# A change to a kernel

A Trainium2 kernel in raw Bass. Each change is traced through the code before it is run; then its result is given, and at the end why.

## The inputs

The reference program's inputs, by name, type and shape:

~~~text
x: float32 [4, 64, 256, 256]
L0_conv_z: float32 [1, 256, 33]
L0_conv_Xw1: float32 [33, 64]
L0_conv_Xb1: float32 [64]
L0_conv_Xw2: float32 [64, 64]
L0_conv_Xb2: float32 [64]
L0_conv_Xw3: float32 [64, 64]
L0_conv_Xb3: float32 [64]
L0_conv_Xwo: float32 [64, 64]
L0_conv_Xfreq: float32 [1, 64]
L0_conv_Yw1: float32 [33, 64]
L0_conv_Yb1: float32 [64]
L0_conv_Yw2: float32 [64, 64]
L0_conv_Yb2: float32 [64]
L0_conv_Yw3: float32 [64, 64]
L0_conv_Yb3: float32 [64]
L0_conv_Ywo: float32 [64, 64]
L0_conv_Yfreq: float32 [1, 64]
L0_conv_bias: float32 [64]
~~~

## The kernel

This version passes the check below.

~~~python
import math
from contextlib import ExitStack
import concourse.bass as bass
from concourse import mybir
F32 = mybir.dt.float32
F32R = mybir.dt.float32r
I32 = mybir.dt.int32
ALU = mybir.AluOpType
ACT = mybir.ActivationFunctionType
AX_X = mybir.AxisListType.X
P = 128
B, C, S = 4, 64, 256
EMB, ORDER = 33, 64
HB = S // P
IMG = HB * S
STRIDE = 9
GROUPS = -(-S // STRIDE)
N_SAMPLES = -(-(B * S * S) // STRIDE)
EPS = 0.01
N_ITER = 5
GLEN = S + P
MAGIC = 1.5 * 2.0 ** 23
TWO_PI = 2 * math.pi
PI_HI = 6.28125
PI_MID = math.floor((TWO_PI - PI_HI) * 2.0 ** 21) / 2.0 ** 21
PI_LO = TWO_PI - PI_HI - PI_MID
PI_BELOW = 3.1415925
MIN_DEC = -math.log(0.01) / 1.5
MAX_DEC = -math.log(0.01) / 0.3
SWEEPS = 2
PER = B // SWEEPS
UNITS = SWEEPS * C
LAST = UNITS - 1
BLOCKS = PER * HB
XW = BLOCKS * S
GW = GROUPS * STRIDE
ZROWS = BLOCKS * GROUPS // 2
ZW = 2 * C + 1
X_SLOTS, T_SLOTS, H_SLOTS = 5, 3, 3
ROWS = P // 2
TROWS = 2
TW = TROWS * XW
SWEEP_TILES = ROWS // TROWS
TILES = SWEEPS * SWEEP_TILES
KEPT = 14
PIECES = 2
O_SLOTS = 4
MASK_COLS = 288
def conv_whiten(nc, x, first, hidden, columns, bias, out):
    g_dram = nc.dram_tensor("filters", [2 * C, GLEN], F32, kind="Internal").ap()
    y_dram = nc.dram_tensor("convolved", [SWEEPS * P, ROWS * XW], F32, kind="Internal").ap()
    with ExitStack() as ctx:
        def sb(name, shape, dt=F32):
            return ctx.enter_context(nc.sbuf_tensor(name, shape, dt))
        def sem(name):
            return ctx.enter_context(nc.semaphore(name))
        kept = sb("kept", [P, KEPT * TW])
        rounded = sb("rounded", [P, 14 * 2 * S], F32R)
        def rounded_at(k, n):
            return rounded[:, k * 2 * S:(k + 1) * 2 * S].rearrange("p (f n) -> p f n", n=n)
        t_hi = [rounded_at(k, S) for k in range(T_SLOTS)]
        t_lo = [rounded_at(3 + k, S) for k in range(T_SLOTS)]
        x_hi = [rounded_at(6 + k, S) for k in range(2)]
        x_lo = [rounded_at(8 + k, S) for k in range(2)]
        v_hi = [rounded_at(10 + k, S) for k in range(2)]
        v_lo = [rounded_at(12 + k, S) for k in range(2)]
        plain = sb("plain", [P, T_SLOTS * 2 * P + 2 * 2 * S + H_SLOTS * 2 * S])
        t_f32 = [plain[:, k * 2 * P:(k + 1) * 2 * P].rearrange("p (f n) -> p f n", n=P) for k in range(T_SLOTS)]
        at = T_SLOTS * 2 * P
        v_f32 = [plain[:, at + k * 2 * S:at + (k + 1) * 2 * S].rearrange("p (f n) -> p f n", n=S) for k in range(2)]
        at += 2 * 2 * S
        hankel = [plain[:, at + k * 2 * S:at + (k + 1) * 2 * S].rearrange("p (f n) -> p f n", n=S)
                  for k in range(H_SLOTS)]
        x_all = sb("x_all", [P, X_SLOTS * XW])
        x_sb = [x_all[:, k * XW:(k + 1) * XW] for k in range(X_SLOTS)]
        y_all = sb("y_all", [P, 2 * XW])
        y_sb = [y_all[:, k * XW:(k + 1) * XW] for k in range(2)]
        masked_all = sb("masked_all", [P, 2 * BLOCKS * GW])
        masked = [masked_all[:, k * BLOCKS * GW:(k + 1) * BLOCKS * GW].rearrange("p (i w) -> p i w", w=GW)
                  for k in range(2)]
        z_all = sb("z_all", [P, ZROWS * ZW])
        z_sb = z_all[:, :].rearrange("p (r m) -> p r m", m=ZW)
        mask = sb("mask", [P, MASK_COLS])
        bias_sb = sb("bias_sb", [P, C])
        ident = sb("ident", [P, P])
        sums, sums_first = sb("sums", [P, C + 1]), sb("sums_first", [P, C + 1])
        small = sb("small", [P, 8])
        col = sb("col", [P, 4])
        chan_i, chan, rate = sb("chan_i", [P, 1], I32), sb("chan", [P, 1]), sb("rate", [P, 1])
        arg, turns, hid, pos_f, pos, decay = (kept[:, k * S:(k + 1) * S] for k in range(6))
        pos_i = pos_f.bitcast(I32)
        filt = kept[:, 6 * S:6 * S + GLEN]
        first_sb = kept[0:EMB, 8 * S:8 * S + 2 * ORDER + S]
        w_sb = kept[:, 10 * S:10 * S + 3 * P].rearrange("p (l n) -> p l n", l=3)
        index, idx, near = (kept[:, 12 * S + k * MASK_COLS:12 * S + (k + 1) * MASK_COLS] for k in range(3))
        o_cols = (O_SLOTS - 1) * TW
        cov, sq, tm, dmat, ym0, ym1, zm0, zm1 = (z_all[:, o_cols + k * P:o_cols + (k + 1) * P] for k in range(8))
        ym, zm = (ym0, ym1), (zm0, zm1)
        ident15, ident_eps, halves, twice = (x_sb[X_SLOTS - 1][:, k * P:(k + 1) * P] for k in range(4))
        t_in = [kept[:, k * TW:(k + 1) * TW] for k in range(KEPT)]
        t_in += [rounded[:, k * TW:(k + 1) * TW].bitcast(F32) for k in range(3)] + [plain[:, 0:TW]]
        after_v = len(t_in)
        t_in += [x_all[:, k * TW:(k + 1) * TW] for k in range(2)]
        after_y = len(t_in)
        t_in += [y_all[:, 0:TW]]
        slots = len(t_in)
        t_out = [z_all[:, k * TW:(k + 1) * TW] for k in range(O_SLOTS - 1)] + [masked_all[:, 0:TW]]
        ps = ctx.enter_context(nc.psum_tensor("ps", [P, 8, S * 2], F32))
        ps_v = [ps[:, 2 * k:2 * k + 2, :] for k in range(2)]
        ps_y = [ps[:, 4 + 2 * k:6 + 2 * k, :] for k in range(2)]
        params_loaded, bias_loaded, w_zeroed = sem("params_loaded"), sem("bias_loaded"), sem("w_zeroed")
        pool_step, ident_ready = sem("pool_step"), sem("ident_ready")
        index_ready, mask_ready = sem("index_ready"), sem("mask_ready")
        pos_ready, f_mm, f_dve, f_sin = sem("pos_ready"), sem("f_mm"), sem("f_dve"), sem("f_sin")
        filt_zeroed, rate_ready = sem("filt_zeroed"), sem("rate_ready")
        decay_ready, filt_ready, filt_stored = sem("decay_ready"), sem("filt_ready"), sem("filt_stored")
        x_loaded = [sem(f"x_loaded{k}") for k in range(X_SLOTS)]
        hankel_loaded = [sem(f"hankel_loaded{k}") for k in range(H_SLOTS)]
        flipped, t_lo_done = sem("flipped"), sem("t_lo_done")
        x_hi_done, x_lo_done = sem("x_hi_done"), sem("x_lo_done")
        v_mm, v_hi_done, v_lo_done = sem("v_mm"), sem("v_hi_done"), sem("v_lo_done")
        y_mm, y_half_mm, y_done, y_half_done = sem("y_mm"), sem("y_half_mm"), sem("y_done"), sem("y_half_done")
        masked_done, z_done, z_last_done = sem("masked_done"), sem("z_done"), sem("z_last_done")
        y_stored = [sem(f"y_stored{k}") for k in range(2)]
        kept_loaded = sem("kept_loaded")
        cov_mm, cov_out = sem("cov_mm"), sem("cov_out")
        n_mm, n_dve, n_act = sem("n_mm"), sem("n_dve"), sem("n_act")
        sums_ready, d_ready = sem("sums_ready"), sem("d_ready")
        t_loaded = [sem(f"t_loaded{k}") for k in range(slots)]
        t_mm = [sem(f"t_mm{u}") for u in range(2)]
        t_act, t_dve = sem("t_act"), sem("t_dve")
        t_stored = [sem(f"t_stored{k}") for k in range(O_SLOTS)]
        def wait(eng, s, value):
            if value > 0:
                eng.wait_ge(s, value)
        def bank(t, u):
            return (t % 2) * 4 + 2 * u
        def row_block(slot, h):
            return x_sb[slot].rearrange("p (b h w) -> p b h w", b=PER, h=HB)[:, :, h, :]
        def z_of(c):
            return z_sb[:, :, 0:2 * C].rearrange("p r (j c) -> p r j c", j=2)[:, :, :, c]
        def grouped(k, lo, hi):
            return masked[k][:, lo:hi, :].rearrange("p i w -> p (i w)").rearrange("p (r j u) -> p r j u", j=2, u=STRIDE)
        def by_image(flat):
            return flat.rearrange("p (b h w) -> p b h w", h=HB, w=S)
        def mask_of(sweep, b, n):
            return bass.AP(tensor=mask, offset=7 * (PER * sweep + b), ap=[[MASK_COLS, P], [7, n], [8, HB], [1, S]])
        def masked_of(k, b, n):
            return masked[k].rearrange("p (b h) w -> p b h w", h=HB)[:, b:b + n, :, 0:S]
        half = [slice(b * IMG, (b + 1) * IMG) for b in range(PER)]
        last_y, last_x = LAST % 2, LAST % X_SLOTS
        block = ctx.enter_context(nc.Block())
        @block.sync
        def _(sp):
            sp.dma_start(first_sb, first).then_inc(params_loaded, 16)
            sp.dma_start(col[:], columns).then_inc(params_loaded, 16)
            sp.wait_ge(w_zeroed, 1)
            for k in range(2):
                h = slice(k * ORDER, (k + 1) * ORDER)
                sp.dma_start(w_sb[h, :, h], hidden[h, :].rearrange("p (l n) -> p l n", l=3)
                             ).then_inc(params_loaded, 16)
            def load_x(q):
                if q >= UNITS:
                    return
                wait(sp, y_done, q - X_SLOTS + 1)
                sp.dma_start(x_sb[q % X_SLOTS], x[q]).then_inc(x_loaded[q % X_SLOTS], 16)
            def load_hankel(q):
                if q >= UNITS:
                    return
                k = q % H_SLOTS
                wait(sp, flipped, q - H_SLOTS + 1)
                wait(sp, t_lo_done, q - H_SLOTS + 1)
                src = bass.AP(tensor=g_dram.tensor, offset=(q % C) * GLEN, ap=[[1, P], [C * GLEN, 2], [1, S]])
                sp.dma_start(hankel[k], src).then_inc(hankel_loaded[k], 16)
            def store_y(q):
                if q < 0:
                    return
                k = q % 2
                wait(sp, y_done, q + 1)
                for h in range(2):
                    dst = bass.AP(tensor=y_dram.tensor, offset=((q // C) * P + h * C + q % C) * ROWS * XW,
                                  ap=[[XW, ROWS], [1, XW]])
                    sp.dma_start(dst, y_sb[k][h * ROWS:(h + 1) * ROWS, :]).then_inc(y_stored[k], 16)
            def tile_in(t, lo, hi):
                sweep, rows = t // SWEEP_TILES, t % SWEEP_TILES
                return bass.AP(tensor=y_dram.tensor, offset=sweep * P * ROWS * XW + rows * TW + lo,
                               ap=[[ROWS * XW, P], [1, hi - lo]])
            def load_kept(q):
                n = (q - (C + 4)) // 2
                if q % 2 or not 0 <= n < KEPT * PIECES:
                    return
                w = TW // PIECES
                lo = n % PIECES * w
                for k in range(2):
                    sp.wait_ge(y_stored[k], 32 * (C // 2))
                sp.dma_start(kept[:, n * w:(n + 1) * w], tile_in(n // PIECES, lo, lo + w)).then_inc(kept_loaded, 16)
            for q in range(4):
                load_x(q)
            sp.dma_start(bias_sb[:], bias.to_broadcast([P, C])).then_inc(bias_loaded, 16)
            sp.wait_ge(filt_ready, 1)
            sp.dma_start(g_dram, filt).then_inc(filt_stored, 16)
            sp.wait_ge(filt_stored, 16)
            for q in range(5):
                load_hankel(q)
            for q in range(UNITS):
                load_x(q + 4)
                store_y(q - 1)
                load_hankel(q + 5)
                load_kept(q)
            def load_tile(t):
                sp.dma_start(t_in[t % slots], tile_in(t, 0, TW)).then_inc(t_loaded[t % slots], 16)
            def store_tile(t):
                sp.dma_start(out[t], t_out[t % O_SLOTS]).then_inc(t_stored[t % O_SLOTS], 16)
            sp.wait_ge(y_mm, UNITS)
            for t in range(KEPT, after_v):
                load_tile(t)
            store_y(LAST)
            for t in range(after_v, after_y):
                load_tile(t)
            for k in range(2):
                sp.wait_ge(y_stored[k], 32 * (UNITS // 2))
            sp.wait_ge(masked_done, LAST)
            sp.wait_ge(z_last_done, PER)
            for t in range(after_y, slots):
                load_tile(t)
            for t in range(TILES):
                if t + slots < TILES:
                    sp.wait_ge(t_mm[1], t + 1)
                    load_tile(t + slots)
                sp.wait_ge(t_act, t + 1)
                sp.wait_ge(t_dve, t + 1)
                store_tile(t)
            for k in range(O_SLOTS):
                sp.wait_ge(t_stored[k], 16 * (TILES // O_SLOTS))
        @block.gpsimd
        def _(pool):
            n_step = [0]
            def chained(ins):
                n_step[0] += 1
                ins.then_inc(pool_step, 1)
                pool.wait_ge(pool_step, n_step[0])
            def split_x(q):
                if q >= UNITS:
                    return
                k = q % 2
                wait(pool, x_hi_done, q + 1)
                nc.gpsimd.tensor_tensor(x_lo[k], row_block(q % X_SLOTS, 0), x_hi[k].bitcast(F32),
                                        ALU.subtract).then_inc(x_lo_done, 1)
            nc.gpsimd.memset(w_sb, 0.0).then_inc(w_zeroed, 1)
            nc.gpsimd.iota(pos_i, pattern=[[-1, S]], base=S - 1, channel_multiplier=0)
            chained(nc.gpsimd.iota(chan_i[:], pattern=[[0, 1]], base=0, channel_multiplier=1))
            nc.gpsimd.tensor_copy(pos, pos_i)
            nc.gpsimd.tensor_copy(chan[:], chan_i[:]).then_inc(pos_ready, 1)
            nc.gpsimd.memset(filt, 0.0).then_inc(filt_zeroed, 1)
            nc.gpsimd.memset(small[:], 0.0).then_inc(filt_zeroed, 1)
            nc.gpsimd.iota(index.bitcast(I32), pattern=[[1, MASK_COLS]], base=0,
                           channel_multiplier=S % STRIDE).then_inc(index_ready, 1)
            split_x(0)
            for k in range(2):
                nc.gpsimd.memset(masked[k][:, :, S:], 0.0)
            chained(nc.gpsimd.memset(ident[:], 0.0))
            chained(nc.gpsimd.affine_select(out=ident[:], in_=ident[:], compare_op=ALU.not_equal, fill=1.0,
                                            base=0, pattern=[[-1, P]], channel_multiplier=1))
            chained(nc.gpsimd.memset(z_sb[:, :, 2 * C:], 1.0))
            split_x(1)
            def mask_y(q):
                if q < 0:
                    return
                k = q % 2
                wait(pool, y_done, q + 1)
                wait(pool, z_done, q - 1)
                nc.gpsimd.tensor_tensor(masked_of(k, 0, PER), by_image(y_sb[k]), mask_of(q // C, 0, PER),
                                        ALU.mult).then_inc(masked_done, 1)
            for q in range(UNITS):
                split_x(q + 2)
                mask_y(q - 1)
            nc.gpsimd.tensor_scalar(ident15, ident[:], 1.5, None, ALU.mult)
            chained(nc.gpsimd.tensor_scalar(ident_eps, ident[:], EPS, None, ALU.mult))
            for k in range(2):
                nc.gpsimd.tensor_tensor(twice[:, k * C:(k + 1) * C], ident[:, 0:C], ident[:, C:P], ALU.add)
            nc.gpsimd.memset(halves, 0.5).then_inc(ident_ready, 1)
        @block.scalar
        def _(act):
            def flip(q):
                if q >= UNITS:
                    return
                k, h = q % T_SLOTS, q % H_SLOTS
                act.wait_ge(hankel_loaded[h], 16 * (q // H_SLOTS + 1))
                wait(act, y_mm, q - T_SLOTS + 1)
                nc.scalar.copy(t_f32[k], hankel[h][:, :, :P - 1:-1])
                nc.scalar.copy(t_hi[k], hankel[h][:, :, ::-1]).then_inc(flipped, 1)
            def round_x(q):
                if q >= UNITS:
                    return
                k = q % X_SLOTS
                act.wait_ge(x_loaded[k], 16 * (q // X_SLOTS + 1))
                wait(act, v_mm, q - 1)
                nc.scalar.copy(x_hi[q % 2], row_block(k, 0)).then_inc(x_hi_done, 1)
            def round_v(q):
                k = q % 2
                wait(act, v_mm, q + 1)
                wait(act, y_mm, q - 1)
                nc.scalar.copy(v_f32[k], ps_v[k][:, :, S:2 * S])
                nc.scalar.copy(v_hi[k], ps_v[k][:, :, 0:S]).then_inc(v_hi_done, 1)
            act.wait_ge(rate_ready, 1)
            nc.scalar.activation(decay, pos, ACT.Exp, scale=rate[:]).then_inc(decay_ready, 1)
            round_x(0)
            for layer in range(3):
                act.wait_ge(f_dve, layer + 1)
                nc.scalar.activation(hid, arg, ACT.Sin).then_inc(f_sin, 1)
            round_x(1)
            flip(0)
            flip(1)
            for q in range(UNITS):
                round_v(q)
                round_x(q + 2)
                flip(q + 2)
            act.wait_ge(filt_zeroed, 2)
            nc.scalar.activation(small[:, 7:8], small[:, 7:8], ACT.Sqrt)
            act.wait_ge(n_mm, 1)
            nc.scalar.activation(small[:, 1:2], ps[:, 0, 0:1], ACT.Sqrt).then_inc(n_act, 1)
            act.wait_ge(n_act, 1)
            nc.scalar.activation(small[:, 3:4], small[:, 1:2], ACT.Sqrt).then_inc(n_act, 1)
            act.wait_ge(d_ready, 1)
            for t in range(TILES):
                act.wait_ge(t_mm[0], t + 1)
                wait(act, t_stored[t % O_SLOTS], 16 * (t // O_SLOTS))
                src = ps[:, bank(t, 0):bank(t, 0) + 2, :].rearrange("p r n -> p (r n)")
                nc.scalar.activation(t_out[t % O_SLOTS][:, 0:TW // 2], src, ACT.Identity,
                                     bias=small[:, 6:7]).then_inc(t_act, 1)
        @block.vector
        def _(dve):
            step_sem = ctx.enter_context(nc.semaphore("dve_step"))
            n_step = [0]
            def chained(ins):
                n_step[0] += 1
                ins.then_inc(step_sem, 1)
                dve.wait_ge(step_sem, n_step[0])
            dve.wait_ge(pos_ready, 1)
            step = (MAX_DEC - MIN_DEC) / (C - 1)
            chained(nc.vector.tensor_scalar(rate[0:C, :], chan[0:C, :], -step, -MIN_DEC, ALU.mult, ALU.add))
            chained(nc.vector.tensor_scalar(rate[C:P, :], chan[C:P, :], -step, C * step - MIN_DEC, ALU.mult, ALU.add))
            nc.vector.tensor_scalar(rate[:], rate[:], 1.0 / (S - 1), None, ALU.mult).then_inc(rate_ready, 1)
            dve.wait_ge(params_loaded, 16 * 4)
            for layer in range(3):
                dve.wait_ge(f_mm, layer + 1)
                chained(nc.vector.tensor_scalar(arg, ps[:, 0, 0:S], col[:, layer:layer + 1], col[:, 3:4],
                                                ALU.add, ALU.mult))
                chained(nc.vector.tensor_scalar(turns, arg, 1.0 / TWO_PI, MAGIC, ALU.mult, ALU.add))
                chained(nc.vector.tensor_scalar(turns, turns, MAGIC, None, ALU.subtract))
                for part in (PI_HI, PI_MID, PI_LO):
                    chained(nc.vector.scalar_tensor_tensor(arg, turns, -part, arg, ALU.mult, ALU.add))
                nc.vector.tensor_scalar(arg, arg, PI_BELOW, -PI_BELOW, ALU.min, ALU.max).then_inc(f_dve, 1)
                if layer == 0:
                    dve.wait_ge(index_ready, 1)
                    chained(nc.vector.tensor_copy(idx, index.bitcast(I32)))
                    chained(nc.vector.tensor_scalar(near, idx, 1.0 / STRIDE, MAGIC, ALU.mult, ALU.add))
                    chained(nc.vector.tensor_scalar(near, near, MAGIC, float(STRIDE), ALU.subtract, ALU.mult))
                    chained(nc.vector.tensor_tensor(idx, idx, near, ALU.subtract))
                    nc.vector.tensor_scalar(mask[:], idx, 0.0, None, ALU.is_equal).then_inc(mask_ready, 1)
                dve.wait_ge(f_sin, layer + 1)
            dve.wait_ge(decay_ready, 1)
            chained(nc.vector.tensor_scalar(decay[0:C, :], decay[0:C, :], 1.0 / (2 * S), None, ALU.mult))
            dve.wait_ge(filt_zeroed, 1)
            dve.wait_ge(f_mm, 4)
            nc.vector.tensor_tensor(filt[:, 0:S], ps[:, 0, 0:S], decay, ALU.mult).then_inc(filt_ready, 1)
            def split_v(q):
                k = q % 2
                dve.wait_ge(v_hi_done, q + 1)
                nc.vector.tensor_tensor(v_lo[k], ps_v[k][:, :, 0:S], v_hi[k].bitcast(F32),
                                        ALU.subtract).then_inc(v_lo_done, 1)
            def split_t(q):
                if q >= UNITS:
                    return
                k, h = q % T_SLOTS, q % H_SLOTS
                wait(dve, flipped, q + 1)
                nc.vector.tensor_tensor(t_lo[k], hankel[h][:, :, ::-1], t_hi[k].bitcast(F32),
                                        ALU.subtract).then_inc(t_lo_done, 1)
            def finish_y(q):
                if q < 0:
                    return
                k = q % 2
                wait(dve, y_stored[k], 32 * (q // 2))
                wait(dve, masked_done, q - 1)
                wait(dve, y_mm, q + 1)
                nc.vector.scalar_tensor_tensor(y_sb[k], x_sb[q % X_SLOTS], bias_sb[:, q % C:q % C + 1],
                                               ps_y[k].rearrange("p a n -> p (a n)"),
                                               ALU.mult, ALU.add).then_inc(y_done, 1)
            def sum_masked(q):
                if q < 0:
                    return
                wait(dve, masked_done, q + 1)
                nc.vector.tensor_reduce(z_of(q % C), grouped(q % 2, 0, BLOCKS), AX_X, ALU.add).then_inc(z_done, 1)
            def take_sums(to, bank_of_cov):
                for k in range(2):
                    h = slice(k * C, (k + 1) * C)
                    nc.vector.tensor_copy(to[h, 0:C], ps[h, bank_of_cov, h])
                return nc.vector.tensor_copy(to[:, C:C + 1], ps[:, bank_of_cov, 2 * C:ZW])
            split_t(0)
            split_t(1)
            dve.wait_ge(bias_loaded, 16)
            for q in range(UNITS):
                split_v(q)
                finish_y(q - 1)
                split_t(q + 2)
                if q == C + 2:
                    dve.wait_ge(cov_mm, 1)
                    take_sums(sums_first, 2).then_inc(cov_out, 1)
                sum_masked(q - 2)
            def finish_half(b):
                nc.vector.scalar_tensor_tensor(y_sb[last_y][:, half[b]], x_sb[last_x][:, half[b]],
                                               bias_sb[:, C - 1:C], ps_y[last_y][:, b, :], ALU.mult, ALU.add
                                               ).then_inc(y_half_done, 1)
                dve.wait_ge(y_half_done, b + 1)
                return nc.vector.tensor_tensor(masked_of(last_y, b, 1), by_image(y_sb[last_y])[:, b:b + 1],
                                               mask_of(SWEEPS - 1, b, 1), ALU.mult)
            dve.wait_ge(y_stored[last_y], 32 * (LAST // 2))
            dve.wait_ge(masked_done, LAST - 1)
            dve.wait_ge(y_half_mm, 1)
            chained(finish_half(0))
            dve.wait_ge(y_mm, UNITS)
            finish_half(1).then_inc(y_done, 1)
            sum_masked(LAST - 1)
            dve.wait_ge(y_done, UNITS)
            for b in range(PER):
                w = ZROWS // PER
                nc.vector.tensor_reduce(z_of(C - 1)[:, b * w:(b + 1) * w, :], grouped(last_y, b * HB, (b + 1) * HB),
                                        AX_X, ALU.add).then_inc(z_last_done, 1)
            dve.wait_ge(cov_mm, 2)
            chained(take_sums(sums, 0))
            nc.vector.tensor_tensor(sums[:], sums[:], sums_first[:], ALU.add).then_inc(sums_ready, 1)
            chained(nc.vector.memset(cov, 0.0))
            dve.wait_ge(ident_ready, 1)
            dve.wait_ge(cov_mm, 3)
            for k in range(2):
                h = slice(k * C, (k + 1) * C)
                chained(nc.vector.scalar_tensor_tensor(cov[h, h], ps[h, 1, 0:C], 1.0 / N_SAMPLES,
                                                       ident_eps[h, h], ALU.mult, ALU.add))
            nc.vector.tensor_scalar(small[:, 5:6], ps[:, 1, C:C + 1], 1.0 / N_SAMPLES, None, ALU.mult)
            chained(nc.vector.tensor_tensor(sq, cov, cov, ALU.mult))
            nc.vector.tensor_reduce(small[:, 0:1], sq, AX_X, ALU.add).then_inc(n_dve, 1)
            dve.wait_ge(n_act, 1)
            chained(nc.vector.reciprocal(small[:, 2:3], small[:, 1:2]))
            nc.vector.tensor_scalar(ym[0], cov, small[:, 2:3], None, ALU.mult).then_inc(n_dve, 1)
            dve.wait_ge(n_act, 2)
            chained(nc.vector.reciprocal(small[:, 4:5], small[:, 3:4]))
            n = 1
            for it in range(N_ITER):
                if it == 0:
                    nc.vector.scalar_tensor_tensor(tm, ym[0], -0.5, ident15, ALU.mult, ALU.add
                                                   ).then_inc(n_dve, 1)
                else:
                    n += 1
                    dve.wait_ge(n_mm, n)
                    nc.vector.scalar_tensor_tensor(tm, ps[:, 1, 0:P], -0.5, ident15, ALU.mult, ALU.add
                                                   ).then_inc(n_dve, 1)
                a = (it + 1) % 2
                if it < N_ITER - 1:
                    n += 1
                    dve.wait_ge(n_mm, n)
                    nc.vector.tensor_copy(ym[a], ps[:, 2, 0:P])
                    nc.vector.tensor_copy(zm[a], ps[:, 3, 0:P]).then_inc(n_dve, 1)
                else:
                    n += 1
                    dve.wait_ge(n_mm, n)
                    nc.vector.tensor_scalar(dmat, ps[:, 3, 0:P], small[:, 4:5], None, ALU.mult).then_inc(n_dve, 1)
            dve.wait_ge(n_mm, n + 1)
            nc.vector.tensor_scalar(small[:, 6:7], ps[:, 1, 0:1], -1.0, None, ALU.mult).then_inc(d_ready, 1)
            dve.wait_ge(d_ready, 1)
            for t in range(TILES):
                dve.wait_ge(t_mm[1], t + 1)
                wait(dve, t_stored[t % O_SLOTS], 16 * (t // O_SLOTS))
                src = ps[:, bank(t, 1):bank(t, 1) + 2, :].rearrange("p r n -> p (r n)")
                nc.vector.tensor_scalar(t_out[t % O_SLOTS][:, TW // 2:TW], src, small[:, 6:7], None, ALU.add
                                        ).then_inc(t_dve, 1)
        @block.tensor
        def _(pe):
            mm = nc.tensor.matmul
            pe.wait_ge(params_loaded, 16 * 4)
            mm(ps[:, 0, 0:S], first_sb[:, 0:2 * ORDER], first_sb[:, 2 * ORDER:], start=True, stop=True
               ).then_inc(f_mm, 1)
            for layer in range(3):
                pe.wait_ge(f_sin, layer + 1)
                mm(ps[:, 0, 0:S], w_sb[:, layer, :], hid, start=True, stop=True).then_inc(f_mm, 1)
            pe.wait_ge(filt_ready, 1)
            def toeplitz(o, hi, lo, block1, k, f, b):
                for m in range(HB):
                    cols = slice(m * P, (m + 1) * P)
                    wide = o[:, b, m * S:(m + 1) * S]
                    mm(wide, hi[:, b, cols], t_hi[k][:, f, :], start=True, stop=False)
                    mm(wide, hi[:, b, cols], t_lo[k][:, f, :], start=False, stop=False)
                    mm(wide, lo[:, b, cols], t_hi[k][:, f, :], start=False, stop=False)
                    last = mm(o[:, b, m * S + P:(m + 1) * S], block1[:, b, cols], t_f32[k][:, f, :],
                              start=False, stop=True)
                return last
            def make_v(q):
                if q >= UNITS:
                    return
                pe.wait_ge(x_lo_done, q + 1)
                pe.wait_ge(t_lo_done, q + 1)
                wait(pe, v_lo_done, q - 1)
                for b in range(PER):
                    last = toeplitz(ps_v[q % 2], x_hi[q % 2], x_lo[q % 2], row_block(q % X_SLOTS, 1),
                                    q % T_SLOTS, 0, b)
                last.then_inc(v_mm, 1)
            def make_y(q):
                pe.wait_ge(v_lo_done, q + 1)
                wait(pe, y_done, q - 1)
                for b in range(PER):
                    last = toeplitz(ps_y[q % 2], v_hi[q % 2], v_lo[q % 2], v_f32[q % 2], q % T_SLOTS, 1, b)
                    if q == LAST and b == 0:
                        last.then_inc(y_half_mm, 1)
                last.then_inc(y_mm, 1)
            def covariance(bank_of_cov, rows):
                for r in rows:
                    last = mm(ps[:, bank_of_cov, 0:ZW], z_sb[:, r, 0:2 * C], z_sb[:, r, :],
                              start=(r == 0), stop=(r == ZROWS - 1))
                return last
            make_v(0)
            for q in range(UNITS):
                if q == C + 2:
                    pe.wait_ge(z_done, C)
                    covariance(2, range(ZROWS)).then_inc(cov_mm, 1)
                    make_y(q)
                    pe.wait_ge(cov_out, 1)
                    make_v(q + 1)
                    continue
                make_v(q + 1)
                make_y(q)
            pe.wait_ge(z_done, LAST)
            for b in range(PER):
                w = ZROWS // PER
                pe.wait_ge(z_last_done, b + 1)
                last = covariance(0, range(b * w, (b + 1) * w))
            last.then_inc(cov_mm, 1)
            pe.wait_ge(ident_ready, 1)
            pe.wait_ge(sums_ready, 1)
            mm(ps[:, 1, 0:C + 1], twice, sums[:], start=True, stop=True).then_inc(cov_mm, 1)
            pe.wait_ge(n_dve, 1)
            mm(ps[:, 0, 0:1], halves, small[:, 0:1], start=True, stop=True).then_inc(n_mm, 1)
            n = 2
            for it in range(N_ITER):
                a = it % 2
                zz = ident[:] if it == 0 else zm[a]
                if it > 0:
                    n += 1
                    pe.wait_ge(n_dve, n)
                    mm(ps[:, 1, 0:P], zz, ym[a], start=True, stop=True).then_inc(n_mm, 1)
                n += 1
                pe.wait_ge(n_dve, n)
                if it < N_ITER - 1:
                    mm(ps[:, 2, 0:P], ym[a], tm, start=True, stop=True)
                mm(ps[:, 3, 0:P], tm, zz, start=True, stop=True).then_inc(n_mm, 1)
            pe.wait_ge(n_dve, n + 1)
            mm(ps[:, 1, 0:1], dmat, small[:, 5:6], start=True, stop=True).then_inc(n_mm, 1)
            pe.wait_ge(d_ready, 1)
            for t in range(TILES):
                if t < KEPT:
                    pe.wait_ge(kept_loaded, 16 * KEPT * PIECES)
                k = t % slots
                wait(pe, t_loaded[k], 16 * (t // slots + (1 if k >= KEPT else 0)))
                for u in range(2):
                    wait(pe, t_dve if u else t_act, t - 1)
                    for r in range(2):
                        w = (2 * u + r) * IMG
                        last = mm(ps[:, bank(t, u) + r, :], dmat, t_in[k][:, w:w + IMG], start=True, stop=True)
                    last.then_inc(t_mm[u], 1)
def kernel(**inputs):
    import numpy as np
    import concourse.bacc as bacc
    from concourse.bass_utils import run_bass_kernel_spmd
    a = {k: np.asarray(v) for k, v in inputs.items()}
    x = a["x"].reshape(SWEEPS, PER, C, HB, P, S).transpose(0, 2, 4, 1, 3, 5).reshape(UNITS, P, XW)
    def both(name):
        return np.concatenate([a[f"L0_conv_{n}{name}"].reshape(ORDER, -1) for n in "XY"], axis=0)
    arrays = {
        "x": x,
        "first": np.concatenate([a["L0_conv_Xw1"], a["L0_conv_Yw1"], a["L0_conv_z"][0, ::-1, :].T], axis=1),
        "hidden": np.concatenate([both("w2"), both("w3"), both("wo")], axis=1),
        "columns": np.concatenate([both("b1"), both("b2"), both("b3"), both("freq")], axis=1),
        "bias": a["L0_conv_bias"].reshape(1, C),
    }
    arrays = {k: np.ascontiguousarray(v) for k, v in arrays.items()}
    nc = bacc.Bacc("TRN2", target_bir_lowering=False, num_devices=1, dynamic_dma_scratch_size=1024)
    aps = [nc.dram_tensor(k, v.shape, mybir.dt.from_np(v.dtype), kind="ExternalInput").ap()
           for k, v in arrays.items()]
    out = nc.dram_tensor("out", [TILES, P, TW], F32, kind="ExternalOutput").ap()
    conv_whiten(nc, *aps, out)
    r = run_bass_kernel_spmd(nc, [arrays], core_ids=[0])
    tiles = r.results[0]["out"].reshape(SWEEPS, SWEEP_TILES, 2, C, TROWS, PER, HB, S)
    return np.ascontiguousarray(tiles.transpose(0, 5, 3, 6, 2, 1, 4, 7)).reshape(B, C, S, S)
~~~

## The check

Each version is built for the chip and then run in the instruction-level simulator with its race detector on. The run must end, and the outputs must be finite and agree with the reference within bounds. A version can fail by a data race, a semaphore race, a deadlock, NaN or inf, wrong values, a read of memory that it has not written, or a refusal by the build. The simulator fills memory that was never written with NaN and refuses most reads of bytes that still belong to an earlier tile.

## Change 1, to the kernel above

~~~diff
--- before.py
+++ after.py
@@ -83,7 +83,7 @@
         mask = sb("mask", [P, MASK_COLS])
         bias_sb = sb("bias_sb", [P, C])
         ident = sb("ident", [P, P])
-        sums, sums_first = sb("sums", [P, C + 1]), sb("sums_first", [P, C + 1])
+        sums, sums_first = sb("sums", [P, C + 1]), sb("sums_first", [P, ZW])
         small = sb("small", [P, 8])
         col = sb("col", [P, 4])
         chan_i, chan, rate = sb("chan_i", [P, 1], I32), sb("chan", [P, 1]), sb("rate", [P, 1])
@@ -94,8 +94,8 @@
         w_sb = kept[:, 10 * S:10 * S + 3 * P].rearrange("p (l n) -> p l n", l=3)
         index, idx, near = (kept[:, 12 * S + k * MASK_COLS:12 * S + (k + 1) * MASK_COLS] for k in range(3))
         o_cols = (O_SLOTS - 1) * TW
-        cov, sq, tm, dmat, ym0, ym1, zm0, zm1 = (z_all[:, o_cols + k * P:o_cols + (k + 1) * P] for k in range(8))
-        ym, zm = (ym0, ym1), (zm0, zm1)
+        cov, sq, t_even, t_odd, dmat, wm, mm_sq, zm = (z_all[:, o_cols + k * P:o_cols + (k + 1) * P] for k in range(8))
+        tm = (t_even, t_odd)
         ident15, ident_eps, halves, twice = (x_sb[X_SLOTS - 1][:, k * P:(k + 1) * P] for k in range(4))
         t_in = [kept[:, k * TW:(k + 1) * TW] for k in range(KEPT)]
         t_in += [rounded[:, k * TW:(k + 1) * TW].bitcast(F32) for k in range(3)] + [plain[:, 0:TW]]
@@ -124,8 +124,11 @@
         y_stored = [sem(f"y_stored{k}") for k in range(2)]
         kept_loaded = sem("kept_loaded")
         cov_mm, cov_out = sem("cov_mm"), sem("cov_out")
-        n_mm, n_dve, n_act = sem("n_mm"), sem("n_dve"), sem("n_act")
-        sums_ready, d_ready = sem("sums_ready"), sem("d_ready")
+        masked_half, sums_ready, sums_upper = sem("masked_half"), sem("sums_ready"), sem("sums_upper")
+        sq_ready, norm_mm, n_act = sem("sq_ready"), sem("norm_mm"), sem("n_act")
+        t_ready, sq_mm, sq_copied = sem("t_ready"), sem("sq_mm"), sem("sq_copied")
+        w_mm, w_copied, z_mm, z_copied = sem("w_mm"), sem("w_copied"), sem("z_mm"), sem("z_copied")
+        d_made, mean_mm, d_ready = sem("d_made"), sem("mean_mm"), sem("d_ready")
         t_loaded = [sem(f"t_loaded{k}") for k in range(slots)]
         t_mm = [sem(f"t_mm{u}") for u in range(2)]
         t_act, t_dve = sem("t_act"), sem("t_dve")
@@ -219,8 +222,8 @@
                 load_tile(t)
             for k in range(2):
                 sp.wait_ge(y_stored[k], 32 * (UNITS // 2))
-            sp.wait_ge(masked_done, LAST)
-            sp.wait_ge(z_last_done, PER)
+            sp.wait_ge(masked_half, PER)
+            sp.wait_ge(z_last_done, 2 * PER)
             for t in range(after_y, slots):
                 load_tile(t)
             for t in range(TILES):
@@ -269,6 +272,11 @@
                 k = q % 2
                 wait(pool, y_done, q + 1)
                 wait(pool, z_done, q - 1)
+                if q == LAST - 1:
+                    for b in range(PER):
+                        nc.gpsimd.tensor_tensor(masked_of(k, b, 1), by_image(y_sb[k])[:, b:b + 1],
+                                                mask_of(SWEEPS - 1, b, 1), ALU.mult).then_inc(masked_half, 1)
+                    return
                 nc.gpsimd.tensor_tensor(masked_of(k, 0, PER), by_image(y_sb[k]), mask_of(q // C, 0, PER),
                                         ALU.mult).then_inc(masked_done, 1)
             for q in range(UNITS):
@@ -317,7 +325,9 @@
                 flip(q + 2)
             act.wait_ge(filt_zeroed, 2)
             nc.scalar.activation(small[:, 7:8], small[:, 7:8], ACT.Sqrt)
-            act.wait_ge(n_mm, 1)
+            act.wait_ge(cov_mm, 2)
+            nc.scalar.copy(sums[C:P, :], ps[C:P, 0, C:ZW]).then_inc(sums_upper, 1)
+            act.wait_ge(norm_mm, 1)
             nc.scalar.activation(small[:, 1:2], ps[:, 0, 0:1], ACT.Sqrt).then_inc(n_act, 1)
             act.wait_ge(n_act, 1)
             nc.scalar.activation(small[:, 3:4], small[:, 1:2], ACT.Sqrt).then_inc(n_act, 1)
@@ -391,11 +401,6 @@
                     return
                 wait(dve, masked_done, q + 1)
                 nc.vector.tensor_reduce(z_of(q % C), grouped(q % 2, 0, BLOCKS), AX_X, ALU.add).then_inc(z_done, 1)
-            def take_sums(to, bank_of_cov):
-                for k in range(2):
-                    h = slice(k * C, (k + 1) * C)
-                    nc.vector.tensor_copy(to[h, 0:C], ps[h, bank_of_cov, h])
-                return nc.vector.tensor_copy(to[:, C:C + 1], ps[:, bank_of_cov, 2 * C:ZW])
             split_t(0)
             split_t(1)
             dve.wait_ge(bias_loaded, 16)
@@ -405,30 +410,41 @@
                 split_t(q + 2)
                 if q == C + 2:
                     dve.wait_ge(cov_mm, 1)
-                    take_sums(sums_first, 2).then_inc(cov_out, 1)
-                sum_masked(q - 2)
+                    nc.vector.tensor_copy(sums_first[:], ps[:, 2, 0:ZW]).then_inc(cov_out, 1)
+                if q < LAST:
+                    sum_masked(q - 2)
             def finish_half(b):
                 nc.vector.scalar_tensor_tensor(y_sb[last_y][:, half[b]], x_sb[last_x][:, half[b]],
                                                bias_sb[:, C - 1:C], ps_y[last_y][:, b, :], ALU.mult, ALU.add
                                                ).then_inc(y_half_done, 1)
+            def mask_half(b):
                 dve.wait_ge(y_half_done, b + 1)
                 return nc.vector.tensor_tensor(masked_of(last_y, b, 1), by_image(y_sb[last_y])[:, b:b + 1],
                                                mask_of(SWEEPS - 1, b, 1), ALU.mult)
+            def sum_half(q, b):
+                w = ZROWS // PER
+                nc.vector.tensor_reduce(z_of(q % C)[:, b * w:(b + 1) * w, :], grouped(q % 2, b * HB, (b + 1) * HB),
+                                        AX_X, ALU.add).then_inc(z_last_done, 1)
             dve.wait_ge(y_stored[last_y], 32 * (LAST // 2))
             dve.wait_ge(masked_done, LAST - 1)
             dve.wait_ge(y_half_mm, 1)
-            chained(finish_half(0))
+            finish_half(0)
+            sum_masked(LAST - 2)
+            dve.wait_ge(z_done, LAST - 1)
+            chained(mask_half(0))
+            dve.wait_ge(masked_half, 1)
+            sum_half(LAST - 1, 0)
+            sum_half(LAST, 0)
             dve.wait_ge(y_mm, UNITS)
-            finish_half(1).then_inc(y_done, 1)
-            sum_masked(LAST - 1)
+            finish_half(1)
+            mask_half(1).then_inc(y_done, 1)
+            dve.wait_ge(masked_half, 2)
+            sum_half(LAST - 1, 1)
             dve.wait_ge(y_done, UNITS)
-            for b in range(PER):
-                w = ZROWS // PER
-                nc.vector.tensor_reduce(z_of(C - 1)[:, b * w:(b + 1) * w, :], grouped(last_y, b * HB, (b + 1) * HB),
-                                        AX_X, ALU.add).then_inc(z_last_done, 1)
+            sum_half(LAST, 1)
             dve.wait_ge(cov_mm, 2)
-            chained(take_sums(sums, 0))
-            nc.vector.tensor_tensor(sums[:], sums[:], sums_first[:], ALU.add).then_inc(sums_ready, 1)
+            nc.vector.tensor_copy(sums[0:C, 0:C], ps[0:C, 0, 0:C])
+            nc.vector.tensor_copy(sums[0:C, C:C + 1], ps[0:C, 0, 2 * C:ZW]).then_inc(sums_ready, 1)
             chained(nc.vector.memset(cov, 0.0))
             dve.wait_ge(ident_ready, 1)
             dve.wait_ge(cov_mm, 3)
@@ -436,36 +452,30 @@
                 h = slice(k * C, (k + 1) * C)
                 chained(nc.vector.scalar_tensor_tensor(cov[h, h], ps[h, 1, 0:C], 1.0 / N_SAMPLES,
                                                        ident_eps[h, h], ALU.mult, ALU.add))
+            chained(nc.vector.tensor_tensor(sq, cov, cov, ALU.mult))
+            nc.vector.tensor_reduce(small[:, 0:1], sq, AX_X, ALU.add).then_inc(sq_ready, 1)
             nc.vector.tensor_scalar(small[:, 5:6], ps[:, 1, C:C + 1], 1.0 / N_SAMPLES, None, ALU.mult)
-            chained(nc.vector.tensor_tensor(sq, cov, cov, ALU.mult))
-            nc.vector.tensor_reduce(small[:, 0:1], sq, AX_X, ALU.add).then_inc(n_dve, 1)
             dve.wait_ge(n_act, 1)
             chained(nc.vector.reciprocal(small[:, 2:3], small[:, 1:2]))
-            nc.vector.tensor_scalar(ym[0], cov, small[:, 2:3], None, ALU.mult).then_inc(n_dve, 1)
+            chained(nc.vector.tensor_scalar(wm, cov, small[:, 2:3], None, ALU.mult))
+            nc.vector.scalar_tensor_tensor(tm[0], wm, -0.5, ident15, ALU.mult, ALU.add).then_inc(t_ready, 1)
             dve.wait_ge(n_act, 2)
-            chained(nc.vector.reciprocal(small[:, 4:5], small[:, 3:4]))
-            n = 1
-            for it in range(N_ITER):
-                if it == 0:
-                    nc.vector.scalar_tensor_tensor(tm, ym[0], -0.5, ident15, ALU.mult, ALU.add
-                                                   ).then_inc(n_dve, 1)
-                else:
-                    n += 1
-                    dve.wait_ge(n_mm, n)
-                    nc.vector.scalar_tensor_tensor(tm, ps[:, 1, 0:P], -0.5, ident15, ALU.mult, ALU.add
-                                                   ).then_inc(n_dve, 1)
-                a = (it + 1) % 2
-                if it < N_ITER - 1:
-                    n += 1
-                    dve.wait_ge(n_mm, n)
-                    nc.vector.tensor_copy(ym[a], ps[:, 2, 0:P])
-                    nc.vector.tensor_copy(zm[a], ps[:, 3, 0:P]).then_inc(n_dve, 1)
-                else:
-                    n += 1
-                    dve.wait_ge(n_mm, n)
-                    nc.vector.tensor_scalar(dmat, ps[:, 3, 0:P], small[:, 4:5], None, ALU.mult).then_inc(n_dve, 1)
-            dve.wait_ge(n_mm, n + 1)
-            nc.vector.tensor_scalar(small[:, 6:7], ps[:, 1, 0:1], -1.0, None, ALU.mult).then_inc(d_ready, 1)
+            nc.vector.reciprocal(small[:, 4:5], small[:, 3:4])
+            for it in range(N_ITER - 1):
+                dve.wait_ge(sq_mm, it + 1)
+                nc.vector.tensor_copy(mm_sq, ps[:, 1, 0:P]).then_inc(sq_copied, 1)
+                if it > 0:
+                    dve.wait_ge(z_mm, it)
+                    nc.vector.tensor_copy(zm, ps[:, 3, 0:P]).then_inc(z_copied, 1)
+                dve.wait_ge(w_mm, it + 1)
+                nc.vector.scalar_tensor_tensor(tm[(it + 1) % 2], ps[:, 2, 0:P], -0.5, ident15, ALU.mult, ALU.add
+                                               ).then_inc(t_ready, 1)
+                if it < N_ITER - 2:
+                    nc.vector.tensor_copy(wm, ps[:, 2, 0:P]).then_inc(w_copied, 1)
+            dve.wait_ge(z_mm, N_ITER - 1)
+            nc.vector.tensor_scalar(dmat, ps[:, 3, 0:P], small[:, 4:5], None, ALU.mult).then_inc(d_made, 1)
+            dve.wait_ge(mean_mm, 1)
+            nc.vector.tensor_scalar(small[:, 6:7], ps[:, 4, 0:1], -1.0, None, ALU.mult).then_inc(d_ready, 1)
             dve.wait_ge(d_ready, 1)
             for t in range(TILES):
                 dve.wait_ge(t_mm[1], t + 1)
@@ -511,54 +521,57 @@
                     if q == LAST and b == 0:
                         last.then_inc(y_half_mm, 1)
                 last.then_inc(y_mm, 1)
-            def covariance(bank_of_cov, rows):
+            def covariance(bank_of_cov, rows, first):
                 for r in rows:
                     last = mm(ps[:, bank_of_cov, 0:ZW], z_sb[:, r, 0:2 * C], z_sb[:, r, :],
-                              start=(r == 0), stop=(r == ZROWS - 1))
+                              start=(r == first), stop=(r == ZROWS - 1))
                 return last
             make_v(0)
             for q in range(UNITS):
                 if q == C + 2:
                     pe.wait_ge(z_done, C)
-                    covariance(2, range(ZROWS)).then_inc(cov_mm, 1)
+                    covariance(2, range(ZROWS), 0).then_inc(cov_mm, 1)
                     make_y(q)
                     pe.wait_ge(cov_out, 1)
                     make_v(q + 1)
                     continue
                 make_v(q + 1)
                 make_y(q)
-            pe.wait_ge(z_done, LAST)
+            pe.wait_ge(v_lo_done, LAST)
+            mm(ps[:, 0, 0:ZW], ident[:], sums_first[:], start=True, stop=False)
+            pe.wait_ge(z_done, LAST - 1)
             for b in range(PER):
                 w = ZROWS // PER
-                pe.wait_ge(z_last_done, b + 1)
-                last = covariance(0, range(b * w, (b + 1) * w))
+                pe.wait_ge(z_last_done, 2 * (b + 1))
+                last = covariance(0, range(b * w, (b + 1) * w), -1)
             last.then_inc(cov_mm, 1)
             pe.wait_ge(ident_ready, 1)
             pe.wait_ge(sums_ready, 1)
+            pe.wait_ge(sums_upper, 1)
             mm(ps[:, 1, 0:C + 1], twice, sums[:], start=True, stop=True).then_inc(cov_mm, 1)
-            pe.wait_ge(n_dve, 1)
-            mm(ps[:, 0, 0:1], halves, small[:, 0:1], start=True, stop=True).then_inc(n_mm, 1)
-            n = 2
-            for it in range(N_ITER):
-                a = it % 2
-                zz = ident[:] if it == 0 else zm[a]
+            pe.wait_ge(sq_ready, 1)
+            mm(ps[:, 0, 0:1], halves, small[:, 0:1], start=True, stop=True).then_inc(norm_mm, 1)
+            for it in range(N_ITER - 1):
+                pe.wait_ge(t_ready, it + 1)
+                mm(ps[:, 1, 0:P], tm[it % 2], tm[it % 2], start=True, stop=True).then_inc(sq_mm, 1)
                 if it > 0:
-                    n += 1
-                    pe.wait_ge(n_dve, n)
-                    mm(ps[:, 1, 0:P], zz, ym[a], start=True, stop=True).then_inc(n_mm, 1)
-                n += 1
-                pe.wait_ge(n_dve, n)
-                if it < N_ITER - 1:
-                    mm(ps[:, 2, 0:P], ym[a], tm, start=True, stop=True)
-                mm(ps[:, 3, 0:P], tm, zz, start=True, stop=True).then_inc(n_mm, 1)
-            pe.wait_ge(n_dve, n + 1)
-            mm(ps[:, 1, 0:1], dmat, small[:, 5:6], start=True, stop=True).then_inc(n_mm, 1)
-            pe.wait_ge(d_ready, 1)
+                    wait(pe, z_copied, it - 1)
+                    mm(ps[:, 3, 0:P], tm[it % 2], tm[0] if it == 1 else zm, start=True, stop=True).then_inc(z_mm, 1)
+                pe.wait_ge(sq_copied, it + 1)
+                wait(pe, w_copied, it)
+                mm(ps[:, 2, 0:P], mm_sq, wm, start=True, stop=True).then_inc(w_mm, 1)
+            pe.wait_ge(t_ready, N_ITER)
+            pe.wait_ge(z_copied, N_ITER - 2)
+            mm(ps[:, 3, 0:P], tm[(N_ITER - 1) % 2], zm, start=True, stop=True).then_inc(z_mm, 1)
+            pe.wait_ge(d_made, 1)
+            mm(ps[:, 4, 0:1], dmat, small[:, 5:6], start=True, stop=True).then_inc(mean_mm, 1)
             for t in range(TILES):
                 if t < KEPT:
                     pe.wait_ge(kept_loaded, 16 * KEPT * PIECES)
                 k = t % slots
                 wait(pe, t_loaded[k], 16 * (t // slots + (1 if k >= KEPT else 0)))
+                if t == 1:
+                    pe.wait_ge(d_ready, 1)
                 for u in range(2):
                     wait(pe, t_dve if u else t_act, t - 1)
                     for r in range(2):
~~~

### Trace

1. The diff, in order.
- `sums_first` grows from C+1=65 to ZW=129 columns.
- The z_all scratch is renamed: cov, sq, t_even, t_odd, dmat, wm, mm_sq, zm (8 × P).
- The `n_mm`/`n_dve` counters become one semaphore per event.
- SP waits before the last tile load: `masked_half` ≥ 2, `z_last_done` ≥ 4.
- Pool masks q=6 in two halves, on `masked_half`.
- ACT copies `sums[C:P, :]` from `ps[C:P, 0, C:ZW]`.
- DVE: whole-bank copy to `sums_first`, halved tail sums, new Newton loop.
- PE: covariance bank 0 is seeded with ident × sums_first, a new iteration, the mean goes to bank 4, and the `d_ready` wait moves to t==1.

2. Constants. UNITS=8, LAST=7, PER=2, BLOCKS=4, GROUPS=29, ZROWS=58, w=29, XW=1024, TW=2048, IMG=512. ps_v[k] uses banks 2k and 2k+1; ps_y[k] uses banks 4+2k and 5+2k. `sums_first` grows by 256 bytes per partition. In bytes: kept 114688, rounded 28672, plain (768+1024+1536)·4=13312, x_all 20480, y_all 8192, masked_all 2·4·261·4=8352, z_all 58·129·4=29928, mask 1152, bias 256, ident 512, sums 260, sums_first 516, small 32, col 16, chan_i, chan and rate 12. The sum is 226380. 224 KiB is 229376, and the scratch setting of 1024 leaves 228352. About 1972 bytes remain. Padding of the few small tensors to 32 bytes adds under 200. It fits.

3. Scratch extent: o_cols=3·2048=6144, plus 8·128=1024, ends at 7168, within 7482. t_out takes z_all 0..6143 and masked_all 0..2047. The scratch is therefore apart from the output slots. It overlaps z rows from 6144/129=47.6 on, which covariance reads. Memset of cov follows `cov_mm >= 2`, which comes after the last covariance matmul. Closed.

4. Pool at q=6: mask_y(6) runs in loop trip q=7. It waits `y_done` ≥ 7 and `z_done` ≥ 5. y_done reaches 7 through finish_y(6), in DVE trip 7. z_done: sum_masked(q-2) runs for q<7, so units 0..4 are summed by trip 6, giving z_done=5. Slot masked[0] was last read by sum_masked(4), the fifth. Closed. mask_of(SWEEPS-1=1, b, 1) has offset 7·(2+b), matching the former offset 7·2 with step 7.

5. DVE tail. After the loop, finish_half(0) writes y_sb[1]. It first waits `y_stored[1]` ≥ 96 and `masked_done` ≥ 6; pool increments masked_done for units 0..5, six in total. Closed. Then sum_masked(5) waits masked_done ≥ 6 and gives z_done=6. `dve.wait_ge(z_done, 6)` holds. mask_half(0) writes masked[1], read by sum_masked(5), which is completed. `masked_half` ≥ 1 precedes sum_half(6,0), which reads masked[0] blocks 0:2. Rows 0..28 of z for columns 2 and 3 are written, and chained orders mask_half(0) before sum_half(7,0). Is 2·261/(2·9)=29 rows? Yes.

6. Does writing z here conflict with the first-sweep covariance? It ended before cov_mm=1, which DVE waited on in trip 6. Unit 4's sum came in trip 6 after that wait. Closed.

7. Second half: `y_mm` ≥ 8, finish_half(1), y_half_done ≥ 2, mask_half(1) increments y_done. How many y_done? finish_y gives 7 (units 0..6), and this makes 8. store_y(7) waits 8, and finish_half(0) was waited on before this. Masked[1] half 1 was read by sum_masked(5), already waited. sum_half(6,1), then y_done ≥ 8, then sum_half(7,1). Increments in order make z_last_done = 1,2 for half 0 and 3,4 for half 1. PE waits 2 and 4. Every y_half_done wait is met by a single order.

8. Is `masked_half` ≥ 1 ambiguous? Pool increments twice; instructions on Pool complete in order per the strict queue, and the semaphore fires when all eight cores signal. The halves are disjoint. First completion is half 0. Closed.

9. PE seed. `v_lo_done` ≥ 7 and then mm into bank 0 with stop=False. Bank 0 holds ps_v[0], whose last user is unit 6. Readers: round_v(6) on ACT, split_v(6) on DVE. split_v(6) is v_lo_done=7, following v_hi_done=7, which follows both ACT copies in the ACT queue. make_y(7) already waited v_lo_done ≥ 8. Closed. sums_first: written on DVE with cov_out; PE waited cov_out ≥ 1 in trip 6. ident: Pool chained it early. Does PE have an order on Pool's ident write? x_lo_done increments from split_x(2) follow the chained waits, and PE waits x_lo_done ≥ 3. Closed.

10. Does the seed give the right value? ident^T @ sums_first = first-sweep covariance, 129 columns, all 128 partitions. Later matmuls have start=(r == -1) false, so they accumulate on set bits over the same columns. The last row 57 has stop. Both operands are F32. No other start in bank 0 lies between. In the first sweep, the z columns 0..63 with 64..127 cross terms are finite.

11. Is sums_first fully read while bank 2 is intact? DVE copies ps[:,2,0:129] after cov_mm ≥ 1. Bank 2 belongs to ps_v[1]; make_v(7) waits cov_out. Covariance at trip 6 used bank 2, after make_v(6) in banks 0 and 1; v(5) in bank 2 was read by units up to v_lo_done=6, waited in make_y(5). Closed.

12. Sums and bank 0 concurrency. ACT reads `ps[C:P, 0, C:ZW]`, partitions 64..127; DVE reads partitions 0..63 of bank 0. Different quadrants of one bank run clean in the Trainium skill's PSUM page. The ACT part has columns 64..128 → 65 columns, matching sums width. Lower: 0:64 into 0:64, and column 128 into 64. Upper: columns 64..127 then 128. Correct layout. Does a race checker track by whole bank? The skill page's rule is bank × quadrant, and the halves are quadrant aligned.

13. ACT before that: `small[:,7:8]` sqrt, touched otherwise only by Pool's earlier memset, behind `filt_zeroed` ≥ 2. sums_ready fires on the second DVE copy; the first copy into `sums[0:C,0:C]` precedes it on DVE's strict FIFO, so its completion is covered. PE waits ident_ready, sums_ready and sums_upper. Bank 1 was ps_v[0]; readers are done. `twice` combines halves: out partition m sums k=m mod 64. Correct.

14. Norm: cov chained, sq, reduce → sq_ready. small[:,5:6] is now written after the reduce, from bank 1 column 64. PE's first squaring writes bank 1 after t_ready ≥ 1; t_ready's instruction follows the small[5] read on DVE, with chained waits between on later completions. Closed. The mean matmul reads small[5] after d_made. Closed. Norm matmul in bank 0 with start: ACT's and DVE's reads of bank 0 precede it through sums_upper and sums_ready.

15. Maths. Let T=1.5I-0.5W, W=ZY. W0=cov/norm, Z1=T0, W' = T²W (commuting symmetric). For it=0: bank1=T0², bank2=mm_sq·wm=W1; T1=1.5I-0.5W1. it=1: z = T1·T0 = Z2. it=2: Z3, it=3: Z4; final: T4·Z4 = Z5. Five iterations as before. All matrices are symmetric up to rounding; lhsT.T with T² is exactly symmetric in formula. Is the uncoupled form unstable? With five steps, W_{k+1}=T²W evaluates with rounding growth that may exceed coupled form. Cov of the x·bias+conv output, EPS=0.01; errors remain small in fp32: asymmetry or noncommutation of about 1e-7 grows by at most ~2.25 per step for small eigenvalues.

16. Semaphores by trip. it=0: PE waits t_ready 1, sq; DVE waits sq_mm 1, copies to mm_sq; PE waits sq_copied 1, w_copied 0, w_mm 1; DVE waits w_mm 1, writes tm[1], t_ready 2, wm copied → w_copied 1. Overwrite of wm after w_mm ≥ 1. it=1: PE t_ready 2; squares into bank 1: its reader done by sq_copied 1. z: wait 0, tm[1]×tm[0] into bank 3, z_mm 1. DVE: sq_mm 2; mm_sq overwritten, last read by the w_mm 1 matmul, done. z_mm 1 → zm, z_copied 1. PE: sq_copied 2, w_copied 1, bank 2 written: its readers (tm write, wm copy) done by w_copied 1. DVE w_mm 2 writes tm[0], read by z matmul it=1, done by z_mm 1.

17. it=2: PE t_ready 3; z waits z_copied 1; bank 3 free. DVE z_mm 2 → zm. it=3: z waits z_copied 2; z_mm 3; w waits w_copied 3 (it<3 gives three). DVE writes tm[0], t_ready 5. Final: t_ready 5, z_copied ≥ 3 (trips 1,2,3 give three), tm[0] with zm; z_mm 4. DVE waits z_mm ≥ 4. No deadlock. Bank conflicts: PE writing bank 3 while DVE reads bank 1, different banks; in trip it+1, PE squares bank 1 while DVE copies bank 2. Fine. DVE reading bank 2 for wm while PE writes bank 3: fine.

18. RAW on DVE: `reciprocal(small[:,4:5])` is not chained; dmat reads it far later. Is there a wait that proves its completion? DVE's subsequent sq_copied / t_ready increments are waited by PE, whose sq_mm/w_mm DVE waits for; in-order completion covers it. reciprocal(small[4]) precedes tm[1] on DVE; PE's t_ready ≥ 2 → sq_mm 2 → DVE. Closed. wm read by the first t: chained.

19. Bank 4 mean: writer PE, previous users ps_y[0] (unit 6), read by finish_y(6) before y_done 7. PE order: cov_mm and n chain transitively follow DVE. Then tile 0 uses banks bank(0,u)+r = 0..3, while DVE reads bank 4. Tile 1 uses banks 4..7, with d_ready waited at t==1. Tile 0 overwrites banks 0..3: bank 3 read by dmat, done by d_made; bank 0 read by ACT sqrt into small[1], seen through n_act; bank 2 read by t, wm; bank 1 by mm_sq. All ordered by d_made. Tile 0's dmat is done at d_made. ACT tile 0 waits d_ready.

20. SP: y_all slot loaded after y_stored, masked_half ≥ 2, z_last_done ≥ 4. Readers of y_all beside the stores: the Pool masks and DVE mask_half. Pool's earlier masks precede masked_half; mask_half(1) by z_last_done 4. x_all slots load after store_y(7): readers done by y_done 8; Pool's ident15 region is in x slot 4, columns 4096 on, outside 0..4095. Slot 4 was last used by unit 4. masked_all as t_out[3]: tile 3 comes after everything.

21. ident15 is written by Pool un-chained but ident_ready follows; unchanged. Unused `masked_done` LAST waits: sum_masked and finish_y go to at most 6: finish_y(6) waits 5. sum_masked(6) is not called. Pool mask_y(6) waits are met without cycle: z_done 5 in DVE trip 6. PE's `z_done` ≥ 6 is met.

22. Weighing: semaphores, banks and shapes close. The riskiest access is ACT and DVE reading bank 0 together, closed by the C:P and 0:C quadrant split; the numerical change of the iteration is the second risk. The forecast is a pass.

Verdict before the run: it passes the check (chance of passing: 80 in 100).

### Result

The version passed the check. It also gave the right result on a Trainium2 chip.

## Why change 1 passed

A near version failed with a data race:

~~~text
RaceCondition: Single-core race (core 0)
WRITE(y_all) without proper synchronization with prior op READ(y_all) which is Pool instruction #272, but this WRITE is only synchronized with Pool instructions through #271.
Prior Instruction I-2104 :  PL TensorTensor wait:S[z_done]>=124 out=[dt.float32@masked_all_set+1044:[[2088, 128], [261, 4], [1, 256]]] in=[dt.float32@y_all_set+1024:[[2048, 128], [1, 1024]], dt.float32@mask_set+14:[[288, 128], [7, 2], [8, 2], [1, 256]]] op=AluOpType.mult  update:S[masked_done]++1
[cut]
~~~

From that version to this one:

~~~diff
--- before.py
+++ after.py
@@ -327,5 +327,5 @@
             nc.scalar.activation(small[:, 7:8], small[:, 7:8], ACT.Sqrt)
             act.wait_ge(cov_mm, 2)
-            nc.scalar.copy(sums[C:P, 0:C], ps[C:P, 0, C:P]).then_inc(sums_upper, 1)
+            nc.scalar.copy(sums[C:P, :], ps[C:P, 0, C:ZW]).then_inc(sums_upper, 1)
             act.wait_ge(norm_mm, 1)
             nc.scalar.activation(small[:, 1:2], ps[:, 0, 0:1], ACT.Sqrt).then_inc(n_act, 1)
@@ -427,4 +427,5 @@
                                         AX_X, ALU.add).then_inc(z_last_done, 1)
             dve.wait_ge(y_stored[last_y], 32 * (LAST // 2))
+            dve.wait_ge(masked_done, LAST - 1)
             dve.wait_ge(y_half_mm, 1)
             finish_half(0)
@@ -444,5 +445,5 @@
             dve.wait_ge(cov_mm, 2)
             nc.vector.tensor_copy(sums[0:C, 0:C], ps[0:C, 0, 0:C])
-            nc.vector.tensor_copy(sums[:, C:C + 1], ps[:, 0, 2 * C:ZW]).then_inc(sums_ready, 1)
+            nc.vector.tensor_copy(sums[0:C, C:C + 1], ps[0:C, 0, 2 * C:ZW]).then_inc(sums_ready, 1)
             chained(nc.vector.memset(cov, 0.0))
             dve.wait_ge(ident_ready, 1)
~~~

Decisive rule, from the code: before DVE overwrites `y_sb[1]`, the last Pool read of that slot must be proven complete.

With C=64, UNITS is 128 and LAST is 127. `finish_half(0)` writes half of slot 1, which Pool's unit 125 mask read. `finish_y(126)` proves only `masked_done` 125, units 0 to 124. In the old loop, `sum_masked(125)` at q=127 also waited for 126. The new `if q < LAST` removes that wait from before the write and puts the sum after `finish_half(0)`. What remains ahead of the write is `dve.wait_ge(masked_done, LAST - 1)`, that is 126; it was redundant before and is now needed.

The near version lacks exactly that line. Its message gives a Pool multiply reading `y_all_set+1024`, with mask offset 14 (second sweep) and `z_done` at least 124, which is q-1 for q=125. The writing instruction is not printed, but the code leaves only `finish_half(0)`: it is the first write of slot 1 after unit 125's mask, and the later ones come after waits that cover that mask. Its `masked_done` wait stops one Pool instruction short, matching #272 against #271.

The split of bank 0 between ACT on partitions C:P and DVE on 0:C also holds: the Trainium skill's PSUM page allows different quadrants of one bank at the same time.

The trace in hindsight. The forecast was right. Step 5 decided it, naming the `masked_done` wait before `finish_half(0)`, but with a wrong count and without noting the wait lost from the loop.

Step 2, "UNITS=8, LAST=7": 128 and 127. This carries on:
- Step 4, "q=6", "`y_done` ≥ 7", "`z_done` ≥ 5": 126, 127, 125.
- Step 5, "≥ 96", "`masked_done` ≥ 6", "columns 2 and 3": 2016, 126, channels 62 and 63.
- Step 6, "trip 6", "Unit 4's": 66, 64.
- Step 7, "`y_mm` ≥ 8": 128.
- Step 9, "`v_lo_done` ≥ 7": 127.
- Step 11, "make_v(7)": 67.
- Step 19, "unit 6": 126.
- Step 20, "unit 4": 124.
- Step 21, "finish_y(6) waits 5": 126 waits 125.

The orderings survive the recount. The result settles the accuracy doubt of step 15 for this input.

To carry over. When a loop's last trip loses a reduction that also waited on another engine, recount which semaphore value still proves that engine's last read of the slot before the next write, using the real loop constants.
